# A change to a kernel

A Trainium2 kernel in raw Bass. Each change is traced through the code before it is run; then its result is given, and at the end why.

## The inputs

From the reference program:

~~~python
kernel_name = 'mk_xattn_ffn_d2_seqx_r8_b82d88'
~~~

The reference program's inputs, by name, type and shape:

~~~text
x: float32 [1, 1024, 128]
ctx_1024: float32 [1, 6404, 128]
L0_xattn_ln_m_g: float32 [128]
L0_xattn_ln_m_b: float32 [128]
L0_xattn_ln_l_g: float32 [128]
L0_xattn_ln_l_b: float32 [128]
L0_xattn_Wq: float32 [128, 1024]
L0_xattn_Wkv: float32 [128, 2048]
L0_xattn_Wout: float32 [1024, 128]
L0_ffn_controller: float32 [128, 32, 4]
L0_ffn_f1: float32 [128, 32, 4, 32]
L0_ffn_bias: float32 [32, 4, 32]
L0_ffn_f2: float32 [32, 4, 32, 128]
L1_xattn_w_cq: float32 [128]
L1_xattn_b_cq: float32 []
L1_xattn_w_c: float32 [128]
L1_xattn_b_c: float32 []
L1_xattn_w_q: float32 [128]
L1_xattn_b_q: float32 []
L1_xattn_W_l: float32 [128, 512]
L1_xattn_b_l: float32 [128]
L1_ffn_Wc: float32 [128, 32, 4]
L1_ffn_bc: float32 [32, 4]
L1_ffn_W1: float32 [32, 4, 128, 32]
L1_ffn_b1: float32 [32, 4, 32]
L1_ffn_W2: float32 [32, 4, 128, 32]
L1_ffn_b2: float32 [32, 4, 128]
~~~

## The kernel

This version passes the check below. Parts that the changes do not touch are left out, as marked.

~~~python
import struct
from contextlib import ExitStack
import concourse.bass as bass
from concourse import mybir
F32 = mybir.dt.float32
F16 = mybir.dt.float16
BF16 = mybir.dt.bfloat16
ALU = mybir.AluOpType
ACT = mybir.ActivationFunctionType
AX = mybir.AxisListType
P = 128
TOKENS, CONTEXT, D = 1024, 6404, 128
# ... lines 13 to 17 left out
HEADS, DH = 16, 64
INNER = HEADS * DH
# ... lines 20 to 25 left out
VCOLS = 2 * DH + 1
HALF = TOKENS // 2
PAIRS = FULL_TILES // 2
UNITS = 2 * (PAIRS + 1)
# ... lines 30 to 38 left out
        self.engine, self.sem, self.count = engine, sem, 0
# ... lines 40 to 45 left out
class Scope(ExitStack):
# ... lines 47 to 50 left out
    def sb(self, name, shape, dtype=F32):
        return self.enter_context(self.nc.sbuf_tensor(f"{self.name}_{name}", shape, dtype))
    def ps(self, name, shape, dtype=F32):
        return self.enter_context(self.nc.psum_tensor(f"{self.name}_{name}", shape, dtype))
    def sem(self, name):
        sem = self.nc.alloc_semaphore(name=f"{self.name}_{name}")
# ... lines 57 to 74 left out
def norm_moments(dve, steps, ns, lo, hi, n=P):
    st = ns.stats
    a, b, var, mean = (t[0:n, lo:hi] for t in (ns.a, ns.b, ns.var, ns.mean))
    steps.done(dve.tensor_tensor(a, st[0:n, lo:hi, 1], st[0:n, lo:hi, 4], op=ALU.add))
    steps.done(dve.tensor_tensor(b, st[0:n, lo:hi, 1], st[0:n, lo:hi, 4], op=ALU.subtract))
    steps.link(dve.tensor_tensor(var, st[0:n, lo:hi, 2], st[0:n, lo:hi, 5], op=ALU.add))
    steps.done(dve.tensor_scalar(mean, a, 0.5, None, ALU.mult))
    steps.done(dve.tensor_scalar(var, var, 1.0 / D, EPS, ALU.mult, ALU.add))
    steps.link(dve.tensor_tensor(b, b, b, op=ALU.mult))
    dve.scalar_tensor_tensor(var, b, 0.25, var, ALU.mult, ALU.add).then_inc(ns.var_ready, 1)
def norm_rstd(dve, steps, ns, lo, hi, turn, n=P):
    var, std, r, a = (t[0:n, lo:hi] for t in (ns.var, ns.std, ns.rstd, ns.a))
    dve.wait_ge(ns.std_ready, turn)
    steps.link(dve.reciprocal(r, std))
    steps.link(dve.tensor_tensor(a, r, r, op=ALU.mult))
    steps.link(dve.tensor_tensor(a, a, var, op=ALU.mult))
    steps.link(dve.tensor_scalar(a, a, -0.5, 1.5, ALU.mult, ALU.add))
    steps.link(dve.tensor_tensor(r, r, a, op=ALU.mult))
def norm_sqrt(act, ns, lo, hi, turn, n=P):
    act.wait_ge(ns.var_ready, turn)
    act.activation(ns.std[0:n, lo:hi], ns.var[0:n, lo:hi], ACT.Sqrt).then_inc(ns.std_ready, 1)
def normalize(dve, out, in_, ns, t, n=P):
    return dve.tensor_scalar(out, in_, ns.mean[0:n, t:t + 1], ns.rstd[0:n, t:t + 1], ALU.subtract, ALU.mult)
def column(vector):
    return vector.rearrange("(p one) -> p one", one=1)
def spread_columns(a, n):
    return a.rearrange("p (k one) -> p k one", one=1).to_broadcast([a.shape[0], a.shape[1], n])
def stage_prepare(nc, pers, A):
    sc = Scope(nc, "prep", pers.whole)
    with sc:
# ... lines 105 to 107 left out
        wq = sc.sb("wq", [P, HEADS * DH])
        wkv = sc.sb("wkv", [P, 2 * HEADS * DH])
# ... lines 110 to 112 left out
        T = [pers.banks[:, n, :] for n in range(NF)]
# ... lines 114 to 120 left out
        zeroed, ident_ready = sc.sem("zeroed"), sc.sem("ident_ready")
# ... lines 122 to 125 left out
        X, kvh, kvl, ident = pers.X, pers.kvh, pers.kvl, pers.ident
# ... lines 127 to 132 left out
        def _(sp):
            sp.dma_start(X[:, :, :], A["x"][0].rearrange("(t p) d -> p t d", p=P)).then_inc(x_in, 16)
# ... lines 135 to 140 left out
        def _(act):
# ... lines 142 to 147 left out
            for n in range(CL):
                norm_sqrt(act, nk, n * PER, (n + 1) * PER, n + 1)
                if n == CL // 2:
                    act.wait_ge(w_in, 32)
                    act.activation(pers.wk_h[:, :], wkv[:, 0:INNER], ACT.Copy).then_inc(w_high, 1)
                    act.activation(pers.wq_h[:, :], wq[:, :], ACT.Copy).then_inc(w_high, 1)
                    act.activation(pers.wv_h[:, :], wkv[:, INNER:2 * INNER], ACT.Copy).then_inc(w_high, 1)
            norm_sqrt(act, nk, CTX_TILES, CTX_TILES + 1, CL + 1, TAIL)
            act.wait_ge(g_in, 64)
            for c in range(K_CHUNKS):
# ... lines 158 to 161 left out
                parts = []
                for t in tiles_of(c):
# ... lines 164 to 166 left out
                    if parts and parts[-1][2] == kind:
                        parts[-1][1] = o + n
                    else:
                        parts.append([o, o + n, kind])
                for o0, o1, kind in parts:
# ... lines 172 to 180 left out
        def _(pool):
            pool.memset(ident[:, :], 0.0).then_inc(zeroed, 1)
            pool.wait_ge(zeroed, 1)
            pool.affine_select(out=ident[:, :], in_=ident[:, :], compare_op=ALU.not_equal, fill=1.0, base=0,
                               pattern=[[-1, P]], channel_multiplier=1).then_inc(ident_ready, 1)
# ... lines 186 to 191 left out
        def _(dve):
            steps = Steps(dve, vec)
            dve.wait_ge(x_in, 16)
            for t in range(TOKEN_TILES):
                last = dve.bn_stats(nx.stats[:, t, :], X[:, t, :])
# ... lines 197 to 199 left out
            for t in range(TOKEN_TILES):
                last = normalize(dve, lat[:, t, :], X[:, t, :], nx, t)
# ... lines 202 to 224 left out
            for c in range(K_CHUNKS):
                for t in tiles_of(c):
                    if t < CTX_TILES:
                        i = normalize(dve, ctx[:, t, :], ctx[:, t, :], nk, t)
                    elif t < FULL_TILES:
                        i = normalize(dve, lat[:, t - CTX_TILES, :], lat[:, t - CTX_TILES, :], nl, t - CTX_TILES)
                    else:
                        i = normalize(dve, tail[:, :], tail[:, :], nk, CTX_TILES, TAIL)
                    i.then_inc(tile_ready, 1)
                if c >= 2:
                    low_parts(c - 2)
            low_parts(K_CHUNKS - 2)
            low_parts(K_CHUNKS - 1)
        @block.tensor
        def _(pe):
            pe.wait_ge(ident_ready, 1)
            for c in range(K_CHUNKS):
                if c >= NF:
                    pe.wait_ge(high_ready, c - NF + 1)
                for t in tiles_of(c):
                    pe.wait_ge(tile_ready, t + 1)
                    n = TAIL if t == FULL_TILES else P
                    src = ctx[:, t, :] if t < CTX_TILES else lat[:, t - CTX_TILES, :] if t < FULL_TILES else tail[:, :]
                    last = pe.transpose(T[c % NF][:, (t % 4) * P:(t % 4) * P + n], src, ident[0:n, 0:n])
                last.then_inc(transposed, 1)
def stage_attention(nc, pers, A):
    sc = Scope(nc, "att", pers.whole)
    with sc:
        kc = sc.sb("kc", [P, 2, KEY_TILES * P], F16)
        kd = sc.sb("kd", [P, 2, KEY_TILES * P], F16)
# ... lines 255 to 261 stand in the diff
        stage_h = [sc.sb(f"stage_h{n}", [P, BANK], F16) for n in range(NR)]
        stage_l = [sc.sb(f"stage_l{n}", [P, BANK], F16) for n in range(NR)]
        stage_v = [sc.sb(f"stage_v{n}", [P, 2, 4, VCOLS], F16) for n in range(NR)]
        part = sc.sb("part", [P, TOKEN_TILES, K_CHUNKS])
# ... lines 266 to 272 stand in the diff
        k_low = nc.dram_tensor("k_low", (INNER, KEYS), F16, kind="Internal").ap()
# ... lines 274 to 289 stand in the diff
        first_out = [sc.sem(f"first_out{n}") for n in range(NF)]
        first_copied, first_high = sc.sem("first_copied"), sc.sem("first_high")
        k_in, q_in, v_in = ([sc.sem(f"{n}_in{e}") for e in range(2)] for n in "kqv")
        kvh, kvl, ident, att = pers.kvh, pers.kvl, pers.ident, pers.att
        FIRST_BANKS = [S[0], S[1], S[2], X[1]]
        FIRST_FULL = [att[:, n, 0:BANK] for n in range(NF)]
        parts = part[:, :, :].rearrange("p j c -> p (j c)")
        FIRST_LOW = [att[:, n, BANK:BANK + BANK // 2].bitcast(F16) for n in range(NF)]
        EXP0, HIGH0, LOW0, SPLIT0, NORM0, OUT0 = 2, 3, 3, 3, 1, 32
        MEAN_PAIR = struct.unpack('f', struct.pack('2e', 1.0 / DH, 1.0 / DH))[0]
        SIDE = PAIRS + 1
        LAST = UNITS - 1
        SLOTS = TOKEN_TILES * K_CHUNKS
        PERIODS, OFFSET = UNITS // 2, 12
        HALF_TILES, HEAD_TILES = 2 * PAIRS + 1, 2 * (2 * PAIRS + 1)
        WINDOW = SLOTS // PERIODS
        Q_TASKS, KQ_TASKS = 2, 2 + K_CHUNKS
        V_TASKS = -(-KEY_TILES // 4)
        TASKS = KQ_TASKS + V_TASKS
        BACK_AT, FRONT_AT = 13, 27
        KQ_AT = sorted([*range(0, PERIODS, 2), 9, 19])
        V_AT = [w for w in range(23) if w % 3 != 2 and w != BACK_AT]
        EARLY = WINDOW * (PERIODS - OFFSET)
        FIRST_ORDER = [(j, c) for c in range(K_CHUNKS) for j in range(4)]
        FIRST_ORDER += [(4, c) for c in range(EARLY - len(FIRST_ORDER))]
        def dyn(i, size=1):
            return slice(i, i + size)
        def kwidth(c):
# ... lines 318 to 332 left out
        def place(b, g, i=0):
            return b * HEAD_TILES + g // SIDE * HALF_TILES + 2 * (g % SIDE) + i
        def tiles(g):
            p = g % SIDE
            return list(enumerate((2 * p, 2 * p + 1) if p < PAIRS else (FULL_TILES,)))
        def unit_of(n):
            b, x = divmod(n, HEAD_TILES)
            h, y = divmod(x, HALF_TILES)
            return b, h * SIDE + y // 2, y % 2
# ... lines 342 to 347 left out
        def _(sp):
# ... lines 349 to 360 left out
            def write_v(i, n):
# ... lines 362 to 364 left out
                c = slice(tt[0] * VCOLS, (tt[0] + w) * VCOLS)
                o = v_all[2 * i * P:(2 * i + 2) * P, c].rearrange("(a p) c -> p a c", p=P)
                sp.dma_start(o, stage_v[r][:, :, 0:w, :].rearrange("p a t c -> p a (t c)")).then_inc(v_out[r], 16)
                if w < len(tt):
                    c = slice(FULL_TILES * VCOLS, KEY_TILES * VCOLS)
# ... lines 370 to 385 left out
            def load_v(m):
                e, whole = m % 2, FULL_TILES * VCOLS
                sp.dma_start(v[:, e, 0:FULL_TILES, :].rearrange("p t c -> p (t c)"),
                             v_all[m * P:(m + 1) * P, 0:whole]).then_inc(v_in[e], 16)
                sp.dma_start(v[0:TAIL, e, FULL_TILES, :], v_all[m * P:m * P + TAIL, whole:KEY_TILES * VCOLS])\
# ... lines 391 to 403 left out
            for b in range(HEADS):
                i, e = divmod(b, 2)
                projecting = i + 1 < HEADS // 2
                for w in range(PERIODS):
                    if w == 0 and b + 1 < HEADS:
# ... lines 409 to 414 left out
                        if b and not e:
                            sp.wait_ge(low_done, LOW0 + b * UNITS)
                            load_v(b + 1)
                    if projecting:
# ... lines 419 to 422 left out
                        elif n is not None:
                            write_v(i + 1, n)
                        if e and w == V_AT[-1] + 1:
                            for r in range(NR):
                                sp.wait_ge(v_out[r], v_writes(i + 2, r))
                            sp.wait_ge(low_done, LOW0 + b * UNITS)
                            load_v(b + 1)
        @block.gpsimd
        def _(pool):
            def first_low(n):
# ... lines 433 to 442 left out
                for a in range(2):
                    y = full[:, 0:w * P].rearrange("p (t a d) -> p a t d", a=2, d=DH)[:, a, :, :]
                    last = pool.tensor_tensor(v[:, a, t0:t0 + w, DH + 1:VCOLS], y, v[:, a, t0:t0 + w, 0:DH],
                                              op=ALU.subtract)
                if w < len(vtiles(n)):
                    last.then_inc(tail_ready, 1)
                    pool.wait_ge(tail_ready, 1)
                    y = full[0:TAIL, w * P:(w + 1) * P].rearrange("p (a d) -> p a d", d=DH)
                    last = pool.tensor_tensor(v[0:TAIL, :, FULL_TILES, DH + 1:VCOLS], y,
# ... lines 452 to 459 left out
            pool.memset(v[0:TAIL, :, FULL_TILES, DH:DH + 1], 1.0).then_inc(v_ready, 1)
            pool.wait_ge(v_ready, 1)
            pool.memset(v[:, :, 0:FULL_TILES, DH:DH + 1], 1.0).then_inc(v_ready, 1)
            for n in range(Q_TASKS, TASKS):
                if n == KQ_TASKS:
                    pool.wait_ge(v_ready, 2)
                first_low(n)
            for r in range(NR):
                pool.memset(stage_v[r][:, :, :, :], 1.0).then_inc(v_ready, 1)
            def head(b):
                for g in range(UNITS):
                    pool.wait_ge(exp_done, EXP0 + place(b, g) + len(tiles(g)))
                    pool.wait_ge(low_done, LOW0 + b * UNITS + g - 2)
                    if g % SIDE == 0:
                        pool.wait_ge(low_split, SPLIT0 + b * UNITS + g)
                    w = BANK if g % SIDE == PAIRS else 2 * BANK
                    p = prob[g % NP][:, :]
                    if g % SIDE == PAIRS:
                        pool.wait_ge(low_split, SPLIT0 + b * UNITS + g)
                    pool.tensor_tensor(prob_low[g % NL][:, 0:w], p[:, 0:w], p.bitcast(BF16)[:, 1:2 * w:2],
                                       op=ALU.subtract).then_inc(low_split, 1)
            for b in range(HEADS):
                head(b)
        @block.tensor
        def _(pe):
            def project_kq(i, n, out):
                wh, wl = (pers.wq_h, pers.wq_l) if n < Q_TASKS else (pers.wk_h, pers.wk_l)
                wh, wl = wh[:, dyn(i * P, P)], wl[:, dyn(i * P, P)]
# ... lines 488 to 492 left out
            def project_v(i, n, out):
                wh, wl = pers.wv_h[:, dyn(i * P, P)], pers.wv_l[:, dyn(i * P, P)]
# ... lines 495 to 507 left out
            def window(m, e, k, turn):
                if k == 0:
                    pe.wait_ge(q_in[e], 48 * (turn + 1))
                    pe.wait_ge(k_in[e], 48 * (turn + 1))
                for x in range(WINDOW):
                    j, c = divmod(WINDOW * k + x, K_CHUNKS)
                    if x % 2 == 0:
                        pe.wait_ge(max_taken, 2 + m * SLOTS + WINDOW * (k - 1) + x + 2)
                    rows, q = (slice(DH, P), qd) if x % 2 else (slice(0, DH), qc)
                    pe.matmul(X[x][:, 0:kwidth(c)], q[rows, e, j * P:(j + 1) * P],
                              kc[rows, e, c * BANK:c * BANK + kwidth(c)], start=True, stop=True).then_inc(max_scored, 1)
            def spread_top(m, half):
                if m == half == 0:
                    pe.wait_ge(ident_ready, 1)
                pe.wait_ge(top_ready, 2 * m + half + 1)
                for x in range(4):
                    o = Y[:, x * P:(x + 1) * P]
                    j = 4 * half + x
                    last = pe.matmul(o, top[:, j:j + 1].to_broadcast([P, P]), ident_h[:, :], start=True, stop=True)
                last.then_inc(top_spread, 1)
            def score(n):
                b, g, i = unit_of(n)
                e, h, t = b % 2, g // SIDE, tiles(g)[i][1]
                if g % SIDE == 0 and i == 0:
                    pe.wait_ge(top_placed, 2 * b + h + 1)
                pe.wait_ge(exp_done, EXP0 + n - 2)
                q, o = slice(h * HALF, (h + 1) * HALF), S[n % 3]
                pe.matmul(o, kc[:, e, t * P:(t + 1) * P], qc[:, e, q], start=True, stop=False)
                pe.matmul(o, kd[:, e, t * P:(t + 1) * P], qd[:, e, q], start=False, stop=True).then_inc(scored, 1)
            def next_score(b, g, i):
# ... lines 538 to 561 stand in the diff
                pe.wait_ge(low_split, SPLIT0 + b * UNITS + g + 1)
# ... lines 563 to 570 stand in the diff
                n = task_at(e, w) if projecting else None
                m, _, k = window_at(b, e, w)
                if n is not None:
                    pe.wait_ge(max_taken, 2 + m * SLOTS + WINDOW * k + 2)
                    project(i + 1, n, Y)
                elif w == BACK_AT or (w == FRONT_AT and with_max):
                    if with_max:
                        pe.wait_ge(max_taken, 2 + m * SLOTS + WINDOW * k + 2)
                    spread_top(b if w == BACK_AT else b + 1, 1 if w == BACK_AT else 0)
            def side_read(b, e, w, projecting, i):
                n = task_at(e, w) if projecting else None
                if n is not None:
                    pe.wait_ge(y_split, (i + 1) * TASKS + n + 1)
                elif w == BACK_AT:
                    pe.wait_ge(top_placed, 2 * b + 2)
                elif w == FRONT_AT:
                    pe.wait_ge(top_placed, 2 * b + 3)
            def next_window(b, e, w, with_max, projecting, i):
                m, me, k = window_at(b, e, w)
                if with_max or w < OFFSET:
                    if w:
                        side_read(b, e, w - 1, projecting, i)
                    elif b:
                        side_read(b - 1, 1 - e, PERIODS - 1, projecting if e else True, i if e else i - 1)
                    window(m, me, k, m // 2)
            def head(b, e, with_max, projecting, i):
                for g in range(UNITS):
# ... lines 598 to 614 stand in the diff
                    apply_high(b, e, g, 0)
                    next_score(b, g, 0)
                    if g % 2:
                        side(b, e, w, with_max, projecting, i)
                    else:
                        next_window(b, e, w, with_max, projecting, i)
                    if p < PAIRS:
                        apply_high(b, e, g, 1)
                        next_score(b, g, 1)
# ... lines 624 to 631 stand in the diff
                project(0, n, FIRST_BANKS[n % 4])
            def first_slot(x):
                j, c = FIRST_ORDER[x]
                if j == 0:
                    pe.wait_ge(first_copied, Q_TASKS + c + 1)
                pe.wait_ge(max_taken, 2 + x - 1)
                pe.matmul(X[2 + x % 2][:, 0:kwidth(c)], qc[0:DH, 0, j * P:(j + 1) * P],
                          kc[0:DH, 0, c * BANK:c * BANK + kwidth(c)], start=True, stop=True).then_inc(max_scored, 1)
            for n in range(4):
                first_task(n)
            for n in range(4, 4 + SLOTS // 4):
                if n < TASKS:
                    first_task(n)
                for x in (2 * n - 8, 2 * n - 7):
                    first_slot(x)
            for x in (60, 61):
                first_slot(x)
            spread_top(0, 0)
            for x in range(62, 66):
                first_slot(x)
            pe.wait_ge(kd_ready, 1)
            pe.wait_ge(filled, 1)
            pe.wait_ge(constants, 5)
            pe.wait_ge(y_copied, TASKS)
            pe.wait_ge(q_in[0], 48)
            pe.wait_ge(k_in[0], 48)
            for n in range(3):
                score(n)
                for x in (66 + 2 * n, 67 + 2 * n):
                    first_slot(x)
            for b in range(HEADS):
                head(b, b % 2, b + 1 < HEADS, b // 2 + 1 < HEADS // 2, b // 2)
            apply_low(HEADS - 1, 1, LAST - 1)
            apply_low(HEADS - 1, 1, LAST)
        @block.scalar
        def _(act):
            def copy_kq(i, n, src, dst):
                act.wait_ge(y_ready, i * TASKS + n + 1)
                act.activation(dst[:, 0:twidth(n)], src[:, 0:twidth(n)], ACT.Copy).then_inc(y_copied, 1)
            def copy_v(i, n, src):
                r = (n - KQ_TASKS) % NR
                act.wait_ge(y_ready, i * TASKS + n + 1)
                if i == 1 and n < KQ_TASKS + NR:
                    act.wait_ge(v_ready, 2 + NR)
# ... lines 676 to 678 left out
                last = act.activation(stage_v[r][:, :, 0:w, 0:DH],
                                      src[:, 0:w * P].rearrange("p (t a d) -> p a t d", a=2, d=DH), ACT.Copy)
                if w < len(vtiles(n)):
                    last = act.activation(stage_v[r][0:TAIL, :, w, 0:DH],
                                          src[0:TAIL, w * P:(w + 1) * P].rearrange("p (a d) -> p a d", d=DH), ACT.Copy)
                last.then_inc(y_copied, 1)
            def copy_task(i, n):
                if n < KQ_TASKS:
                    r = n % NR
                    act.wait_ge(kq_out[r], OUT0 + 32 * ((i - 1) * len(range(r, KQ_TASKS, NR)) + n // NR))
                    copy_kq(i, n, Y, stage_h[r])
                else:
                    copy_v(i, n, Y)
            def place_top(m, e, half):
                act.wait_ge(top_spread, 2 * m + half + 1)
                act.activation(qd[0:DH, e, half * HALF:(half + 1) * HALF], Y[0:DH, :], ACT.Copy, scale=-1.0, bias=LIFT)\
                   .then_inc(top_placed, 1)
            def exp(n):
                b, g, i = unit_of(n)
                act.wait_ge(scored, n + 1)
                if i == 0:
                    act.wait_ge(high_done, HIGH0 + b * UNITS + g - 2)
                    act.wait_ge(low_split, SPLIT0 + b * UNITS + g - 2)
                act.activation(prob[g % NP][:, i * BANK:(i + 1) * BANK], S[n % 3], ACT.Exp, scale=SCALE)\
                   .then_inc(exp_done, 1)
            def head(b, e, with_max, projecting, i):
                for g in range(UNITS):
                    w = g // 2
# ... lines 707 to 712 stand in the diff
                        elif n is not None:
                            copy_task(i + 1, n)
                        elif w == BACK_AT:
# ... lines 716 to 721 stand in the diff
            for n in range(TASKS):
                if n >= NF:
                    act.wait_ge(y_split, n - NF + 1)
                act.wait_ge(y_ready, n + 1)
                src, full = FIRST_BANKS[n % 4], FIRST_FULL[n % NF]
                if n < KQ_TASKS:
                    act.activation(first_place(n), src[:, 0:twidth(n)], ACT.Copy).then_inc(first_copied, 1)
                    act.activation(full[:, 0:twidth(n)], src[:, 0:twidth(n)], ACT.Copy).then_inc(y_copied, 1)
                else:
                    t0, w = vtiles(n)[0], full_tiles(n)
                    last = act.activation(v[:, :, t0:t0 + w, 0:DH],
                                          src[:, 0:w * P].rearrange("p (t a d) -> p a t d", a=2, d=DH), ACT.Copy)
                    if w < len(vtiles(n)):
                        act.wait_ge(filled, 2)
                        last = act.activation(v[0:TAIL, :, FULL_TILES, 0:DH],
                                              src[0:TAIL, w * P:(w + 1) * P].rearrange("p (a d) -> p a d", d=DH), ACT.Copy)
                    last.then_inc(first_copied, 1)
                    w *= P
                    last = act.activation(full[:, 0:w], src[:, 0:w], ACT.Copy)
                    if full_tiles(n) < len(vtiles(n)):
                        last = act.activation(full[0:TAIL, w:w + P], src[0:TAIL, w:w + P], ACT.Copy)
                    last.then_inc(y_copied, 1)
            place_top(0, 0, 0)
            for r in range(NF):
                act.wait_ge(first_out[r], 16 * len(range(r, KQ_TASKS, NF)))
            for n in range(3):
# ... lines 748 to 753 stand in the diff
                dve.wait_ge(y_copied, i * TASKS + n + 1)
                w = twidth(n)
                dve.tensor_tensor(low[:, 0:w], Y[:, 0:w], high[:, 0:w], op=ALU.subtract).then_inc(y_split, 1)
            def split_v(i, n, src):
                r = (n - KQ_TASKS) % NR
                dve.wait_ge(y_copied, i * TASKS + n + 1)
                w, st = full_tiles(n), stage_v[r]
                for a in range(2):
                    y = src[:, 0:w * P].rearrange("p (t a d) -> p a t d", a=2, d=DH)[:, a, :, :]
                    last = dve.tensor_tensor(st[:, a, 0:w, DH + 1:VCOLS], y, st[:, a, 0:w, 0:DH], op=ALU.subtract)
                if w < len(vtiles(n)):
                    y = src[0:TAIL, w * P:(w + 1) * P].rearrange("p (a d) -> p a d", d=DH)
                    last = dve.tensor_tensor(st[0:TAIL, :, w, DH + 1:VCOLS], y, st[0:TAIL, :, w, 0:DH], op=ALU.subtract)
                last.then_inc(y_split, 1)
            def split_task(i, n):
                if n < KQ_TASKS:
                    split_kq(i, n, stage_h[n % NR], stage_l[n % NR])
                else:
                    split_v(i, n, Y)
            def take(m, k, pair):
# ... lines 774 to 780 stand in the diff
                        dve.tensor_reduce(parts[:, n + x:n + x + 1], X[2 * pair + x][:, 0:kwidth((n + x) % K_CHUNKS)],
                                          axis=AX.X, op=ALU.max).then_inc(max_taken, 1)
            def finish_max(m, half):
                dve.wait_ge(max_taken, 2 + m * SLOTS + (half + 1) * (SLOTS // 2))
                dve.tensor_reduce(top[:, 4 * half:4 * half + 4], part[:, 4 * half:4 * half + 4, :], axis=AX.X, op=ALU.max)\
# ... lines 786 to 797 stand in the diff
                    if with_max or w < OFFSET:
                        take(m, k, 0)
                        take(m, k, 1)
                        if k + 1 in (PERIODS // 2, PERIODS):
                            finish_max(m, 0 if k + 1 < PERIODS else 1)
                    n = task_at(e, w) if projecting else None
                    if n is not None:
                        split_task(i + 1, n)
                    if 2 * w + 2 in (SIDE, UNITS):
                        normalize_half(b, 2 * w // SIDE)
            dve.memset(zeros[:, :], 0.0).then_inc(constants, 1)
            dve.memset(spare[:, 1:2], 0.0).then_inc(normalized, NORM0)
            dve.memset(spare[:, 2:3], 0.0).then_inc(max_taken, 2)
            for r in range(NR):
                dve.memset(spare[:, 4 + r:5 + r], 0.0).then_inc(kq_out[r], OUT0)
                dve.memset(spare[:, 6 + r:7 + r], 0.0).then_inc(v_out[r], OUT0)
            dve.memset(spare[:, 8:9], 0.0).then_inc(constants, 2)
            dve.memset(spare[:, 0:1], 0.0).then_inc(low_split, SPLIT0)
            for k in (kc, kd):
                dve.memset(k[:, :, KEYS:KEY_TILES * P].bitcast(F32), 0.0).then_inc(constants, 1)
            dve.memset(kd[0:DH, 0, 0:KEYS].bitcast(F32), MEAN_PAIR).then_inc(kd_ready, 1)
            for x, (j, c) in enumerate(FIRST_ORDER):
                dve.wait_ge(max_scored, x + 1)
                dve.tensor_reduce(part[:, j, c:c + 1], X[2 + x % 2][:, 0:kwidth(c)], axis=AX.X, op=ALU.max)\
                   .then_inc(max_taken, 1)
                if x + 1 == SLOTS // 2:
                    finish_max(0, 0)
            for b in range(HEADS):
                head(b, b % 2, b + 1 < HEADS, b // 2 + 1 < HEADS // 2, b // 2)
def stage_attention_out(nc, pers, A):
    sc = Scope(nc, "wout", pers.whole)
    KT = HEADS * DH // P
    with sc:
        wout = sc.sb("w", [P, KT, D])
        att_t = [sc.sb(f"att_t{n}", [P, KT, P]) for n in range(2)]
        T = [pers.banks[:, 2 * n:2 * n + 2, :].rearrange("p b (k q) -> p (b k) q", q=P) for n in range(2)]
        Y = [pers.banks[:, 4 + n, 0:D] for n in range(2)]
        w_in, transposed, front_copied, back_copied, multiplied, added = (
            sc.sem(n) for n in ("w_in", "transposed", "front_copied", "back_copied", "multiplied", "added"))
        X, att, ident = pers.X, pers.att, pers.ident
# ... lines 838 to 842 left out
        def _(pe):
            def transpose(j):
# ... lines 845 to 847 left out
                for k in range(KT):
                    last = pe.transpose(T[j % 2][:, k, :], att[:, j, k * P:(k + 1) * P], ident[:, :])
# ... lines 850 to 870 left out
        def _(act):
            for j in range(TOKEN_TILES):
                o, i = copy(act, j, 0)
                act.activation(o, i, ACT.Copy).then_inc(front_copied, 1)
        @block.vector
        def _(dve):
            for j in range(TOKEN_TILES + 1):
# ... lines 878 to 880 left out
                if j >= 1:
                    dve.wait_ge(multiplied, j)
                    dve.tensor_tensor(X[:, j - 1, :], Y[(j - 1) % 2][:, :], X[:, j - 1, :], op=ALU.add)\
                       .then_inc(added, 1)
def stage_experts(nc, pers, A, name, layer, out=None, ahead=None):
    sc = Scope(nc, name, pers.whole)
    second = layer == 1
    W = P // GROUP
    with sc:
# ... lines 890 to 912 left out
        B = [pers.banks[:, i, :] for i in range(NB)]
        names = ("control_in up_in down_in bias_in tie_ready vec normalized transposed copied scored picked "
# ... lines 915 to 917 left out
                 "returned added stored").split()
        s = {x: sc.sem(x) for x in names}
        X, ident = pers.X, pers.ident
        block = sc.enter_context(nc.Block())
        @block.sync
        def _(sp):
# ... lines 924 to 938 left out
            if out is not None:
                view = out[0].rearrange("(t p) d -> p t d", p=P)
                for i in range(2):
                    sp.wait_ge(s["added"], i + 1)
                    sp.dma_start(view[:, 4 * i:4 * i + 4, :], X[:, 4 * i:4 * i + 4, :]).then_inc(s["stored"], 16)
# ... lines 944 to 952 left out
        def _(act):
# ... lines 954 to 959 left out
            for i in range(2):
                act.wait_ge(s["transposed"], i + 1)
                act.activation(n_t[:, i * BANK:(i + 1) * BANK], B[i][:, :], ACT.Copy).then_inc(s["copied"], 1)
            act.wait_ge(s["bias_transposed"], 1)
            act.activation(up_bias_t[:, :], B[6][:, 0:EXPERTS], ACT.Copy).then_inc(s["bias_copied"], 1)
            if second:
                for k in range(EXPERTS // W):
                    act.wait_ge(s["down_transposed"], k + 1)
                    act.activation(down[:, 4 * k:4 * k + 4, :], B[6 + k % 2][:, :].rearrange("p (e d) -> p e d", d=D),
                                   ACT.Copy).then_inc(s["down_copied"], 1)
            act.wait_ge(s["pick_zeroed"], 1)
            for i in range(2):
                act.wait_ge(s["pick_transposed"], i + 1)
                for g in range(W):
                    r = slice(g * GROUP, (g + 1) * GROUP)
                    last = act.activation(pick[r, 4 * i:4 * i + 4, g, :],
                                          B[i][r, :].rearrange("p (t c) -> p t c", c=ES), ACT.Copy)
# ... lines 977 to 983 left out
            for k in range(EXPERTS // W):
                act.wait_ge(s["down_done"], k + 1)
                act.activation(result_t[:, k * 4 * SETS:(k + 1) * 4 * SETS, :],
                               B[k % 4][:, :].rearrange("p (c g) -> p c g", g=GROUPS), ACT.Copy)\
                   .then_inc(s["down_read"], 1)
        @block.vector
        def _(dve):
            steps = Steps(dve, s["vec"])
            for t in range(TOKEN_TILES):
                last = dve.bn_stats(ns.stats[:, t, :], X[:, t, :])
# ... lines 994 to 996 left out
            for t in range(TOKEN_TILES):
                normalize(dve, n[:, t, :], X[:, t, :], ns, t).then_inc(s["normalized"], 1)
# ... lines 999 to 1003 left out
            for i in range(2):
# ... lines 1005 to 1007 left out
                steps.link(dve.scalar_tensor_tensor(logits[:, g, :], B[2 + i][:, :].rearrange("p (g t) -> p g t", t=GROUP),
                                                    bias, tied, ALU.add, ALU.add))
                steps.link(dve.tensor_reduce(largest[:, g], logits[:, g, :], axis=AX.X, op=ALU.max))
                dve.tensor_tensor(pick_t[:, g, :], logits[:, g, :], spread_columns(largest[:, g], GROUP),
# ... lines 1012 to 1017 left out
            for i in range(2):
                dve.wait_ge(s["up_done"], i + 1)
                e = slice(i * EXPERTS // 2, (i + 1) * EXPERTS // 2)
                dve.tensor_tensor(biased[:, e, :], B[i][:, :].rearrange("p (e g) -> p e g", g=GROUPS),
                                  spread_columns(up_bias_t[:, e], GROUPS), op=ALU.add).then_inc(s["biased_ready"], 1)
# ... lines 1023 to 1028 left out
            for k in range(GROUPS // 4):
# ... lines 1030 to 1032 left out
                if second:
# ... lines 1034 to 1036 left out
                    dve.tensor_tensor(o, i_, b, op=ALU.add).then_inc(s["result_copied"], 1)
                else:
                    dve.tensor_copy(o, i_).then_inc(s["result_copied"], 1)
            for i in range(2):
                dve.wait_ge(s["returned"], i + 1)
                x = X[:, 4 * i:4 * i + 4, :]
                dve.tensor_tensor(x, B[6 + i][:, :].rearrange("p (t d) -> p t d", d=D), x, op=ALU.add)\
                   .then_inc(s["added"], 1)
        @block.tensor
        def _(pe):
            for t in range(TOKEN_TILES):
                pe.wait_ge(s["normalized"], t + 1)
# ... lines 1049 to 1119 left out
def stage_cross(nc, pers, A):
    sc = Scope(nc, "cross", pers.whole)
# ... lines 1122 to 1127 left out
    with sc:
        ctx, tail = pers.ctx, pers.ctx_tail
        ctx_h = sc.sb("ctx_h", [P, QT, D], F16)
        ctx_l = sc.sb("ctx_l", [P, QT, D], F16)
        q_h = sc.sb("q_h", [P, CONTEXT], F16)
        q_l = sc.sb("q_l", [P, CONTEXT], F16)
# ... lines 1134 to 1136 left out
        m_h = sc.sb("m_h", [P, TOKENS], F16)
        m_l = sc.sb("m_l", [P, TOKENS], F16)
# ... lines 1139 to 1142 left out
        pt_h = sc.sb("pt_h", [P, NPT, BANK], F16)
        pt_l = sc.sb("pt_l", [P, NPT, BANK], F16)
# ... lines 1145 to 1149 left out
        rden = sc.sb("rden", [P, TOKEN_TILES])
# ... lines 1151 to 1168 left out
        B = [pers.banks[:, i, :] for i in range(8)]
        names = ("w_in bl_in vec normalized transposed copied m_ready m_high m_split q_transposed "
# ... lines 1171 to 1174 left out
                 "c2q_copied factors projected added").split()
        s = {x: sc.sem(x) for x in names}
        X, ident = pers.X, pers.ident
# ... lines 1178 to 1206 left out
        def _(act):
# ... lines 1208 to 1214 left out
            for i in range(2):
                act.wait_ge(s["transposed"], i + 1)
                act.activation(c_t[:, i * BANK:(i + 1) * BANK], B[i][:, :], ACT.Copy).then_inc(s["copied"], 1)
            act.wait_ge(s["m_ready"], 1)
            act.activation(m_h[:, :], m_t[:, :], ACT.Copy).then_inc(s["m_high"], 1)
            act.wait_ge(pers.ctx_in, 32)
            act.activation(ctx_h[0:TAIL, CTX_TILES, :], tail[:, :], ACT.Copy).then_inc(s["rows_high"], 1)
            for k in range(QC):
                act.wait_ge(s["q_transposed"], k + 1)
                act.activation(q_h[:, k * BANK:k * BANK + width(k)], B[3 + k % 3][:, 0:width(k)], ACT.Copy)\
                   .then_inc(s["q_high"], 1)
                t = slice(4 * k, min(4 * k + 4, CTX_TILES))
                act.activation(ctx_h[:, t, :], ctx[:, t, :], ACT.Copy).then_inc(s["rows_high"], 1)
            act.wait_ge(s["wl_transposed"], 1)
            act.activation(wl_t[:, :, :].rearrange("p k o -> p (k o)"), B[6][:, :], ACT.Copy).then_inc(s["wl_copied"], 1)
# ... lines 1230 to 1235 left out
            for i in range(TOKEN_TILES):
                for k in range(QC):
# ... lines 1238 to 1245 left out
                    for lo, hi, n in spans(k):
                        last = act.activation(pt_h[0:n, x, lo:hi], B[3 + (i * QC + k) % 3][0:n, lo:hi], ACT.Copy)
# ... lines 1248 to 1250 left out
            for i in range(2):
                act.wait_ge(s["c2q_transposed"], i + 1)
                act.activation(c2q_t[:, i * BANK:(i + 1) * BANK], B[i][:, :], ACT.Copy).then_inc(s["c2q_copied"], 1)
        @block.vector
        def _(dve):
            steps = Steps(dve, s["vec"])
            for t in range(TOKEN_TILES):
                last = dve.bn_stats(ns.stats[:, t, :], X[:, t, :])
# ... lines 1259 to 1261 left out
            for t in range(TOKEN_TILES):
                normalize(dve, c[:, t, :], X[:, t, :], ns, t).then_inc(s["normalized"], 1)
            dve.wait_ge(s["w_in"], 16 * 7)
            steps.done(dve.tensor_tensor(bs[:, 3:4], bs[:, 0:1], bs[:, 1:2], op=ALU.add))
            dve.wait_ge(steps.sem, steps.count)
            steps.link(dve.tensor_tensor(bs[:, 3:4], bs[:, 3:4], bs[:, 2:3], op=ALU.add))
            dve.wait_ge(s["copied"], 2)
            dve.tensor_scalar(m_t[:, :], c_t[:, :], w[:, 0:1], w[:, 1:2], ALU.mult, ALU.add).then_inc(s["m_ready"], 1)
# ... lines 1270 to 1275 left out
            steps.link(dve.tensor_scalar(level[:, :], B[7][:, 0:TOKEN_TILES], bs[:, 3:4], None, ALU.add))
            def store_chunk(i, k):
# ... lines 1278 to 1281 left out
                dve.tensor_scalar(scores[:, i % 2, k * BANK:k * BANK + width(k)], B[x % 3][:, 0:width(k)], 0.0, None,
                                  ALU.add, ALU.max, accum_out=chunk_max[:, k:k + 1]).then_inc(s["stored"], 1)
            def tile_max(i):
                dve.wait_ge(s["stored"], (i + 1) * QC)
                steps.link(dve.tensor_reduce(top[:, i:i + 1], chunk_max[:, :], axis=AX.X, op=ALU.max))
                dve.tensor_scalar(neg_top[:, i:i + 1], top[:, i:i + 1], -1.0, None, ALU.mult).then_inc(s["max_ready"], 1)
# ... lines 1288 to 1294 left out
            def finish_tile(i):
                dve.wait_ge(s["applied"], (i + 1) * QC)
                steps.link(dve.tensor_reduce(den[:, i:i + 1], den_parts[:, i, :], axis=AX.X, op=ALU.add))
                steps.link(dve.reciprocal(rden[:, i:i + 1], den[:, i:i + 1]))
                dve.tensor_scalar(c2q[:, i, :], B[6 + i % 2][:, 0:D], rden[:, i:i + 1], None, ALU.mult)\
# ... lines 1300 to 1320 left out
            steps.link(dve.tensor_tensor(level[:, :], level[:, :], top[:, :], op=ALU.add))
            dve.tensor_reduce(level_max[:, :], level[:, :], axis=AX.X, op=ALU.max).then_inc(s["level_ready"], 1)
            dve.wait_ge(s["row_ready"], 1)
            dve.tensor_reduce(one_max[:, :], B[4][0:1, 0:P], axis=AX.X, op=ALU.max).then_inc(s["one_ready"], 1)
            dve.wait_ge(s["spread"], 1)
            dve.tensor_scalar(neg_all_max[:, :], B[5][:, 0:1], -1.0, None, ALU.mult).then_inc(s["spread_read"], 1)
            dve.wait_ge(s["summed"], 1)
            steps.link(dve.reciprocal(rsum[:, :], B[4][:, 0:1]))
            steps.link(dve.tensor_scalar(q2c[:, :], B[5][:, 0:1], rsum[:, 0:1], None, ALU.mult))
            steps.done(dve.tensor_scalar(back_t[:, :], c_t[:, :], q2c[:, 0:1], None, ALU.mult))
            dve.wait_ge(s["c2q_copied"], 2)
            dve.tensor_tensor(mixed_t[:, :], c_t[:, :], c2q_t[:, :], op=ALU.mult).then_inc(s["factors"], 1)
            dve.wait_ge(s["bl_in"], 16)
            for i in range(2):
                for t in range(4 * i, 4 * i + 4):
                    last = dve.tensor_tensor(X[:, t, :], X[:, t, :], bl[:, :], op=ALU.add)
            steps.link(last)
            for i in range(2):
                dve.wait_ge(s["projected"], i + 1)
                x = X[:, 4 * i:4 * i + 4, :]
                dve.tensor_tensor(x, B[2 + i][:, :].rearrange("p (t d) -> p t d", d=D), x, op=ALU.add)\
                   .then_inc(s["added"], 1)
        @block.tensor
        def _(pe):
            for t in range(TOKEN_TILES):
                pe.wait_ge(s["normalized"], t + 1)
# ... lines 1347 to 1444 left out
class Persistent:
    def __init__(self, sc):
        self.whole = sc
        self.X = sc.sb("X", [P, TOKEN_TILES, D])
        self.ident = sc.sb("ident", [P, P])
        self.banks = sc.ps("banks", [P, 8, BANK])
def for_later_stages(pers, sc):
    pers.ctx = sc.sb("ctx", [P, CTX_TILES, D])
    pers.ctx_tail = sc.sb("ctx_tail", [TAIL, D])
    pers.next_up = sc.sb("next_up", [P, ES, ESIZE])
    pers.next_down = sc.sb("next_down", [P, EXPERTS, SETS * ESIZE])
    pers.ctx_in, pers.next_in = sc.sem("ctx_in"), sc.sem("next_in")
def for_attention(pers, sc):
    pers.kvh = sc.sb("kvh", [P, KEYS], F16)
    pers.kvl = sc.sb("kvl", [P, KEYS], F16)
    pers.wk_h = sc.sb("wk_h", [P, INNER], F16)
    pers.wk_l = sc.sb("wk_l", [P, INNER], F16)
    pers.wq_h = sc.sb("wq_h", [P, INNER], F16)
    pers.wq_l = sc.sb("wq_l", [P, INNER], F16)
    pers.wv_h = sc.sb("wv_h", [P, HEADS * DH], F16)
    pers.wv_l = sc.sb("wv_l", [P, HEADS * DH], F16)
    pers.att = sc.sb("att", [P, TOKEN_TILES, HEADS * DH])
# ... lines 1467 to 1478 left out
        pers = Persistent(whole)
# ... lines 1480 to 1514 left out
~~~

## The check

Each version is built for the chip and then run in the instruction-level simulator with its race detector on. The run must end, and the outputs must be finite and agree with the reference within bounds. A version can fail by a data race, a semaphore race, a deadlock, NaN or inf, wrong values, a read of memory that it has not written, or a refusal by the build. The simulator fills memory that was never written with NaN and refuses most reads of bytes that still belong to an earlier tile.

## Change 1, to the kernel above

~~~diff
--- before.py
+++ after.py
@@ -255,7 +255,7 @@
         v = sc.sb("v", [P, 2, KEY_TILES, VCOLS], F16)
         qc = sc.sb("qc", [P, 2, TOKENS], F16)
         qd = sc.sb("qd", [P, 2, TOKENS], F16)
-        NP, NL = 3, 3
+        NP, NL, WIDE = 3, 3, 3
         prob = [sc.sb(f"prob{n}", [P, 2 * BANK]) for n in range(NP)]
         prob_low = [sc.sb(f"prob_low{n}", [P, 2 * BANK], F16) for n in range(NL)]
         NR = 2
@@ -266,7 +266,8 @@
         top = sc.sb("top", [P, TOKEN_TILES], F16)
         ident_h = sc.sb("ident_h", [P, P], F16)
         rden = sc.sb("rden", [P, 4])
-        zeros = sc.sb("zeros", [P, 4 * (DH + 1)], F16)
+        zeros = sc.sb("zeros", [P, P], F16)
+        rest = sc.sb("rest", [P, WIDE, DH])
         warm = sc.sb("warm", [1, 1])
         spare = sc.sb("spare", [P, 10])
         k_high = nc.dram_tensor("k_high", (INNER, KEYS), F16, kind="Internal").ap()
@@ -274,16 +275,16 @@
         q_high = nc.dram_tensor("q_high", (INNER, TOKENS), F16, kind="Internal").ap()
         q_low = nc.dram_tensor("q_low", (INNER, TOKENS), F16, kind="Internal").ap()
         v_all = nc.dram_tensor("v_all", (HEADS * P, KEY_TILES * VCOLS), F16, kind="Internal").ap()
-        S = [pers.banks[:, n, :] for n in range(3)]
-        X = [pers.banks[:, 3 + n, :] for n in range(4)]
+        S = [pers.banks[:, 1 + n, :] for n in range(3)]
+        X = [pers.banks[:, 4 + n, :] for n in range(4)]
         Y = X[0]
-        O = pers.banks[:, 7, 0:4 * (DH + 1)]
+        O = pers.banks[:, :, :].rearrange("p b q -> p (b q)")[:, 0:4 * VCOLS].rearrange("p (j c) -> p j c", c=VCOLS)
         names = ("y_ready y_copied y_split constants filled scored exp_done low_split high_done low_done "
-                 "max_scored max_taken top_ready top_spread top_placed inverted normalized tail_ready v_ready kd_ready ident_ready").split()
+                 "max_scored max_taken top_ready top_spread top_placed inverted normalized tail_ready v_ready kd_ready ident_ready rest_copied rest_added").split()
         s = {n: sc.sem(n) for n in names}
         (y_ready, y_copied, y_split, constants, filled, scored, exp_done, low_split, high_done, low_done,
          max_scored, max_taken, top_ready, top_spread, top_placed, inverted, normalized, tail_ready,
-         v_ready, kd_ready, ident_ready) = (s[n] for n in names)
+         v_ready, kd_ready, ident_ready, rest_copied, rest_added) = (s[n] for n in names)
         kq_out = [sc.sem(f"kq_out{n}") for n in range(NR)]
         v_out = [sc.sem(f"v_out{n}") for n in range(NR)]
         NF = 8
@@ -538,24 +539,28 @@
                 n = place(b, g, i) + 3
                 if n < HEADS * HEAD_TILES:
                     score(n)
-            def clear_sums(b, e, g, turn):
+            def sums_free(b, e, g, turn):
                 if g == 0 and turn:
                     pe.wait_ge(v_in[e], 32 * turn)
                 elif g == 0:
                     pe.wait_ge(y_split, TASKS)
                 pe.wait_ge(normalized, NORM0 + 2 * b + g // SIDE)
-                pe.matmul(O, zeros[:, 0:P], zeros[:, :], start=True, stop=False, skip_group_check=True)
+                if b or g:
+                    pe.wait_ge(rest_copied, 2 * b + g // SIDE)
             def apply_high(b, e, g, i):
                 pe.wait_ge(exp_done, EXP0 + place(b, g, i) + 1)
                 t = tiles(g)[i][1]
                 for q in range(4):
                     lo = 2 * (i * BANK + q * P)
                     w = prob[g % NP][:, :].bitcast(BF16)[:, lo + 1:lo + 2 * P:2]
-                    o = q * (DH + 1)
-                    pe.matmul(O[:, o:o + DH + 1], w, v[:, e, t, 0:DH + 1], start=False, stop=False,
-                              skip_group_check=True)
-                    last = pe.matmul(O[:, o:o + DH], w, v[:, e, t, DH + 1:VCOLS], start=False, stop=False,
-                                     skip_group_check=True)
+                    first = g % SIDE == i == q == 0
+                    if q < WIDE:
+                        pe.matmul(O[:, q, :], w, v[:, e, t, :], start=first, stop=False, skip_group_check=True)
+                    else:
+                        pe.matmul(O[:, q, 0:DH + 1], w, v[:, e, t, 0:DH + 1], start=False, stop=False,
+                                  skip_group_check=True)
+                        last = pe.matmul(O[:, q, 0:DH], w, v[:, e, t, DH + 1:VCOLS], start=False, stop=False,
+                                         skip_group_check=True)
                 if i + 1 == len(tiles(g)):
                     last.then_inc(high_done, 1)
             def apply_low(b, e, g):
@@ -563,8 +568,7 @@
                 for i, t in tiles(g):
                     for q in range(4):
                         w = prob_low[g % NL][:, i * BANK + q * P:i * BANK + (q + 1) * P]
-                        o = q * (DH + 1)
-                        last = pe.matmul(O[:, o:o + DH + 1], w, v[:, e, t, 0:DH + 1], start=False, stop=True,
+                        last = pe.matmul(O[:, q, 0:DH + 1], w, v[:, e, t, 0:DH + 1], start=False, stop=True,
                                          skip_group_check=True)
                 last.then_inc(low_done, 1)
             def side(b, e, w, with_max, projecting, i):
@@ -598,17 +602,12 @@
                     p, w = g % SIDE, g // 2
                     if p == 0:
                         next_score(b, g, 0)
-                        if g:
-                            apply_low(b, e, g - 2)
-                        elif b:
-                            apply_low(b - 1, 1 - e, LAST - 1)
+                        if g or b:
+                            apply_low(*((b, e, g - 2) if g else (b - 1, 1 - e, LAST - 1)))
+                            apply_low(*((b, e, g - 1) if g else (b - 1, 1 - e, LAST)))
                         next_window(b, e, w, with_max, projecting, i)
-                        if g:
-                            apply_low(b, e, g - 1)
-                        elif b:
-                            apply_low(b - 1, 1 - e, LAST)
                         next_score(b, g, 1)
-                        clear_sums(b, e, g, i)
+                        sums_free(b, e, g, i)
                         apply_high(b, e, g, 0)
                         apply_high(b, e, g, 1)
                         continue
@@ -624,8 +623,8 @@
                     if p >= 2:
                         apply_low(b, e, g - 2)
             pe.wait_ge(constants, 3)
-            pe.matmul(O, zeros[:, 0:P], zeros[:, :], start=True, stop=True).then_inc(high_done, HIGH0)
-            pe.matmul(O, zeros[:, 0:P], zeros[:, :], start=True, stop=True).then_inc(low_done, LOW0)
+            pe.matmul(O[:, 0, 0:P], zeros[:, :], zeros[:, :], start=True, stop=True).then_inc(high_done, HIGH0)
+            pe.matmul(O[:, 0, 0:P], zeros[:, :], zeros[:, :], start=True, stop=True).then_inc(low_done, LOW0)
             def first_task(n):
                 if n >= 4:
                     pe.wait_ge(y_copied, n - 3)
@@ -707,6 +706,8 @@
                     for x, _ in tiles(g):
                         if place(b, g, x) + 3 < HEADS * HEAD_TILES:
                             exp(place(b, g, x) + 3)
+                        if g % SIDE == x == 0 and (b or g):
+                            copy_rest(*((b, 0) if g else (b - 1, 1)))
                         n = task_at(e, w) if projecting else None
                         if g % 2 == 0 or x:
                             pass
@@ -716,6 +717,11 @@
                             place_top(b, e, 1)
                         elif w == FRONT_AT and with_max:
                             place_top(b + 1, 1 - e, 0)
+            def copy_rest(b, h):
+                act.wait_ge(low_done, LOW0 + b * UNITS + (h + 1) * SIDE)
+                if b or h:
+                    act.wait_ge(rest_added, WIDE * (2 * b + h))
+                act.activation(rest[:, :, :], O[:, 0:WIDE, DH + 1:VCOLS], ACT.Copy).then_inc(rest_copied, 1)
             act.wait_ge(constants, 1)
             act.activation(warm[:, :], zeros[0:1, 0:1], ACT.Exp).then_inc(exp_done, EXP0)
             act.activation(ident_h[:, :], ident[:, :], ACT.Copy).then_inc(ident_ready, 1)
@@ -748,6 +754,7 @@
                 exp(n)
             for b in range(HEADS):
                 head(b, b % 2, b + 1 < HEADS, b // 2 + 1 < HEADS // 2, b // 2)
+            copy_rest(HEADS - 1, 1)
         @block.vector
         def _(dve):
             def split_kq(i, n, high, low):
@@ -774,7 +781,7 @@
                 n = WINDOW * k + 2 * pair
                 dve.wait_ge(max_scored, m * SLOTS + n + 2)
                 if (n + 1) % K_CHUNKS and (n + 2) % K_CHUNKS:
-                    dve.tensor_reduce(parts[:, n:n + 2], pers.banks[:, 3 + 2 * pair:5 + 2 * pair, :], axis=AX.X, op=ALU.max)\
+                    dve.tensor_reduce(parts[:, n:n + 2], pers.banks[:, 4 + 2 * pair:6 + 2 * pair, :], axis=AX.X, op=ALU.max)\
                        .then_inc(max_taken, 2)
                 else:
                     for x in range(2):
@@ -786,12 +793,16 @@
                    .then_inc(top_ready, 1)
             def normalize_half(b, h):
                 dve.wait_ge(low_done, LOW0 + b * UNITS + (h + 1) * SIDE)
-                sums = O.rearrange("p (j c) -> p j c", c=DH + 1)
-                dve.reciprocal(rden[:, :], sums[:, :, DH]).then_inc(inverted, 1)
+                dve.reciprocal(rden[:, :], O[:, :, DH]).then_inc(inverted, 1)
                 dve.wait_ge(inverted, 2 * b + h + 1)
                 o = att[:, 4 * h:4 * h + 4, dyn(b * DH, DH)]
-                dve.tensor_tensor(o, sums[:, :, 0:DH], spread_columns(rden[:, :], DH), op=ALU.mult)\
-                   .then_inc(normalized, 1)
+                dve.tensor_tensor(o, O[:, :, 0:DH], spread_columns(rden[:, :], DH), op=ALU.mult).then_inc(normalized, 1)
+                dve.wait_ge(rest_copied, 2 * b + h + 1)
+                dve.wait_ge(normalized, NORM0 + 2 * b + h + 1)
+                for q in range(WIDE):
+                    o = att[:, 4 * h + q, dyn(b * DH, DH)]
+                    dve.scalar_tensor_tensor(o, rest[:, q, :], rden[:, q:q + 1], o, ALU.mult, ALU.add)\
+                       .then_inc(rest_added, 1)
             def head(b, e, with_max, projecting, i):
                 for w in range(PERIODS):
                     m, _, k = window_at(b, e, w)
~~~

### Trace

**1. Hunks, in order.**
- Constants: `WIDE` = 3 is added.
- SBUF: `zeros` goes from 260 to 128 F16 columns, and `rest` [128, 3, 64] fp32 is new.
- PSUM: S moves to banks 1-3 and X to banks 4-7. O becomes a [128, 4, 129] view of the flattened banks, from bank 0.
- Semaphores: `rest_copied` and `rest_added` are new.
- PE: `clear_sums` becomes `sums_free`, without the zeroing matmul. `apply_high` makes one 129-column matmul for q < 3, with `start=first`. `apply_low` uses the new O indexing.
- PE head: at p == 0 both `apply_low` calls now precede `next_window`. The two warm matmuls write O[:, 0, 0:128].
- ACT: `copy_rest` is added at each half boundary and once at the end.
- DVE: `take` reads banks 4-7. `normalize_half` adds the rest.

**2. Does O leave bank 0?** VCOLS = 129, so the view covers columns 0..515, and 512..515 lie in bank 1 (S[0]). The slots start at 0, 129, 258 and 387. For q < 3 the last column written is 386. For q = 3 only 0:65 is used, columns 387..451. `O[:, :, DH]` reads 64, 193, 322 and 451; `O[:, :, 0:DH]` ends at 450; the rest read ends at 386. The four spill columns are never addressed.

**3. Bank renumbering.** X[0..3] = banks 4..7, and `take` reads 4:6 for pair 0 and 6:8 for pair 1, which match. `FIRST_BANKS` = banks 1, 2, 3, 5, while `first_slot` uses X[2], X[3] = 6, 7. Y = bank 4. The printed lines name no other bank number in this stage.

**4. Is each half cleared without the zeroing matmul?** `first = g % SIDE == i == q == 0` is true only for the first matmul of a half. The Trainium skill's PSUM page says `first_mm` clears the written bits of the whole 2 KiB bank on the quadrants written, and that later matmuls without it overwrite where bits are clear. So q = 0 starts; q = 1 and 2 overwrite disjoint columns; q = 3 overwrites 65 columns and then adds its low part into 64 of them. The next tile accumulates. All outputs cover 128 partitions, so no quadrant is missed. Columns 65..128 of slots 0-2 never see `stop=True`, but that page says `last_mm` has no effect and allows a synchronised read of a partial sum. `last` is bound at q = 3, the final trip.

**5. Arithmetic.** A v row is 64 high columns, a one, then 64 low columns. For q < 3, columns 0..63 receive p·vh, column 64 the sum and 65..128 p·vl. `apply_low` adds prob_low·vh and the sum. The result is (main + rest)·rden: first `o = main*rden`, then `o = rest*rden + o`. For q = 3 the low part is already in main. The terms match the old ones.

**6. Do the waits before O is reused suffice?** PAIRS = 29, as the 6404 context rows and 1024 latents imply, so SIDE = 30 and UNITS = 60.
- At b=0, g=0, `sums_free` waits `normalized` ≥ 1, the initial NORM0, and no `rest_copied`.
- At b=0, g=30 it waits `normalized` ≥ 2 and `rest_copied` ≥ 1.
- At b=1, g=0 the values are 3 and 2; at b=15, g=30 they are 32 and 31.

Each equals the number of halves finished. DVE's later rest addition does not read O, so nothing else must hold the PE.

**7. Reuse of rest.** `copy_rest(0,0)` writes first with no wait on `rest_added`. `copy_rest(b,h)` waits `rest_added` ≥ 3(2b+h), which is three per earlier half, all from DVE. The final call (15,1) waits 93, that is 31 halves. DVE reads after `rest_copied` ≥ 2b+h+1, and the write-then-read of `o` is closed by `normalized` ≥ NORM0+2b+h+1. The write-then-read of `rden` is closed by `inverted`. Each count has one incrementing engine after its initial value.

**8. Can ACT, PE and DVE block one another at g = 30?**
- PE: score(62) needs exps 0..59, and exp 59 was issued at an earlier unit. `apply_low(28)` and `apply_low(29)` then need Pool's splits. Pool's unit 29 needs exp 58 and low units through 26, both already issued.
- ACT: exp(62), whose score precedes those calls, then `copy_rest`, whose `low_done` the two calls supply.
- DVE: at w = 14 it takes and splits first, then `normalize_half(b,0)` waits for `low_done` and `rest_copied`.
- PE again: `next_window` at w=15 needs only w=14 takes and splits, which precede the normalization; `sums_free` follows.

The chain has no cycle.

**9. Boundary b to b+1, and the end.** At g = 0 PE scores place+3, then applies units 58 and 59 of the previous head. ACT issues exp(place+3), then `copy_rest(b-1,1)`, and DVE is in w = 29 of the previous head. The shape is as in step 8. At the end PE's two trailing `apply_low` calls feed the final `copy_rest`, which feeds DVE's last half. `load_v` still waits `low_done` for a whole head, and PE order puts that head's high matmuls before it.

**10. New operands.** `copy_rest` reads [128, 3, 64] fp32 PSUM into a matching SBUF tile, which is legal for ScalarE. `scalar_tensor_tensor` has SBUF inputs from partition 0 and a [128, 1] fp32 scalar. The warm matmul multiplies 128x128 F16 zeros after `constants` ≥ 3, written by the memset of `zeros`. SBUF grows by 768 − 264 = 504 bytes, a small growth.

**11. ACT and DVE in bank 0 together.** `copy_rest` and the reciprocal both wait for the same `low_done` value, and no line orders one after the other. Both are reads, so no byte depends on their order. The PSUM page warns that two engines in one bank and quadrant collide on the chip, reads against reads included. The printed lines do not close that. Whether the check counts two reads as a conflict is not shown; a data race in the usual sense needs a write, and each writer here is ordered by `sums_free`.

**12. Weighing.** Layout, clearing, counts and progress all close. The riskiest new access is ACT's read of O columns 65..386, closed against PE by `pe.wait_ge(rest_copied, 2 * b + g // SIDE)`. The remaining doubt is the unordered read-read sharing of bank 0 in step 11, which would be a bank conflict if the check flags it. The forecast is a pass, with that reservation.

Verdict before the run: it passes the check (chance of passing: 66 in 100).

### Result

The version failed with a data race.

~~~text
PsumBankConflict: PSUM bank conflict (core 0): Activation READ(all_banks) and the earlier DVE READ(all_banks) both use PSUM bank 0, partitions 0-31, and nothing orders them: the earlier instruction is DVE instruction #355 and engine Activation is only synchronized with DVE instructions through #352.
Prior Instruction I-42515 : DVE Reciprocal wait:S[att_low_done]>=33 out=[dt.float32@att_rden_set:[[4, 128], [1, 4]]] in=[dt.float32@all_banks_set+64:[[4096, 128], [129, 4]]]  update:S[att_inverted]++1
Current Instruction I-35956 : ACT Activation wait:S[att_low_done]>=33 out=[dt.float32@att_rest_set:[[192, 128], [1, 192]]] in=[dt.float32@all_banks_set+65:[[4096, 128], [129, 3], [1, 64]], 0, 1, 0] func=ActivationFunctionType.Copy  update:S[att_rest_copied]++1
~~~

## Trying a fix

Step 11 found this: `copy_rest`'s Activation and `normalize_half`'s Reciprocal both wait only for `att_low_done` >= 33, so their bank 0 reads are unordered (ACT knows DVE through #352, not #355). The wait on `rest_copied` belongs before both DVE reads of O; ACT needs nothing later from DVE.

~~~diff
--- before.py
+++ after.py
@@ -794,9 +794,9 @@
             def normalize_half(b, h):
                 dve.wait_ge(low_done, LOW0 + b * UNITS + (h + 1) * SIDE)
+                dve.wait_ge(rest_copied, 2 * b + h + 1)
                 dve.reciprocal(rden[:, :], O[:, :, DH]).then_inc(inverted, 1)
                 dve.wait_ge(inverted, 2 * b + h + 1)
                 o = att[:, 4 * h:4 * h + 4, dyn(b * DH, DH)]
                 dve.tensor_tensor(o, O[:, :, 0:DH], spread_columns(rden[:, :], DH), op=ALU.mult).then_inc(normalized, 1)
-                dve.wait_ge(rest_copied, 2 * b + h + 1)
                 dve.wait_ge(normalized, NORM0 + 2 * b + h + 1)
                 for q in range(WIDE):
~~~

The moved wait puts each half's ACT read before both DVE reads of O. The next `copy_rest` waits for `rest_added` of all earlier halves, which follows those reads on DVE, so the reverse pair is ordered too. ACT never needed the reciprocal or product of the same half, so no cycle arises, and all counts stay. The remaining risk is a second fault in the new PSUM layout that the stop at the first boundary hid. Chance of passing: 88 in 100.

The patched version passed the check.

The run confirms that the moved wait orders the reads of O under the check; the patched version was not run on a chip. The patch cures the fault and gives up only the overlap of the copy with the reciprocal and product. A wait for `normalized` in `copy_rest`, instead of the moved wait, would also order them; with both waits the two engines would block each other. "ACT needs nothing later from DVE" holds only for that half's copy: the next `copy_rest` waits for `rest_added`.

## Why change 1 failed

The deciding rule is on the Trainium skill's PSUM page: two engines may not use one bank and quadrant together, reads against reads included, even at disjoint columns. Before the change, of ScalarE and VectorE only VectorE read O, so its readers shared one queue, and `clear_sums` held TensorE by `normalized`. On a chip the outputs would be at risk if the reads overlap: the page measured a ScalarE read with a VectorE read raising `PSUM_COLLISION` and mostly returning wrong data. This kernel was not run on a chip.

The trace in hindsight. Step 11 found the exact pair and the page's warning, then set it aside: "a data race in the usual sense needs a write". That took a narrower meaning than the PSUM page gives, which counts reads against reads and asks for semaphore guards by bank and quadrant.

Step 12 carried the doubt into "a pass, with that reservation" although no line closed it. It also called the read of O "closed against PE", which answers for the TensorE writer but not for the other reader. Step 7 checked the reuse of `rest` and did not ask who else reads O at that moment.

Step 6 is right that "DVE's later rest addition does not read O", but it leaves the same question unasked. The counts of steps 6 and 7 hold, though the `normalized` values of step 6 exceed the number of halves finished by `NORM0` = 1. The patched version keeps them: three additions per half, and 93 before the final copy.

To carry over. When a change gives a second engine a read of a PSUM bank, find the semaphore that orders it against every other engine's access to that bank and quadrant, reads included; two engines released by the same semaphore value are not ordered by it.
